# Moving the pair index and gate weight work of each four-tile group one slot earlier on ScalarE and VectorE, with the matching waits on the row ring

A Trainium2 kernel in raw Bass, reviewed for correctness before it was run.

## The reference

~~~python
import numpy as np
import jax
import jax.numpy as jnp
def _softmax(x, axis=-1):
    return jax.nn.softmax(x, axis=axis)
def _gelu(x):
    return jax.nn.gelu(x, approximate=True)
def _silu(x):
    return jax.nn.silu(x)
def _sigmoid(x):
    return jax.nn.sigmoid(x)
def _layernorm(x, axis=-1, eps=1e-05):
    m = jnp.mean(x, axis=axis, keepdims=True)
    v = jnp.var(x, axis=axis, keepdims=True)
    return (x - m) / jnp.sqrt(v + eps)
def _scatter_add(tgt, idx, src, axis=0):
    return tgt.at[idx].add(src)
def _segment_sum(src, seg, n):
    return jax.ops.segment_sum(src, seg, n)
kernel_name = 'mk_sandwich_d1_jaxref_r8_a56e11'
def setup_inputs(seed: int=0):
    np.random.seed(seed)
    _w = jnp.asarray
    def _L0_attn_setup():
        import jax, jax.numpy as jnp
        import numpy as np
        DIM = 128
        BATCH = 4
        SEQ = 512
        key = jax.random.key(seed)
        ks = jax.random.split(key, 5)
        s = 1.0 / np.sqrt(DIM)
        x = jax.random.normal(ks[0], (BATCH, SEQ, DIM), dtype=jnp.float32)
        W_in = jax.random.uniform(ks[1], (DIM, DIM), jnp.float32, -s, s)
        b_in = jax.random.uniform(ks[2], (DIM,), jnp.float32, -s, s)
        W_out = jax.random.uniform(ks[3], (DIM, DIM), jnp.float32, -s, s)
        b_out = jax.random.uniform(ks[4], (DIM,), jnp.float32, -s, s)
        decay = jnp.float32(0.25)
        mix = jnp.float32(0.5)
        return {'x': x, 'W_in': W_in, 'b_in': b_in, 'W_out': W_out, 'b_out': b_out, 'decay': decay, 'mix': mix}
    _L0_attn_in = _L0_attn_setup()
    def _L0_ffn_setup():
        import jax, jax.numpy as jnp
        import numpy as np
        E = 8
        TOPK = 2
        D = 128
        F = 512
        B, S = (2, 64)
        def _gmm(x, W, expert_onehot):
            return jnp.einsum('te,td,edf->tf', expert_onehot, x, W)
        key = jax.random.key(seed)
        k1, k2, k3, k4, k5 = jax.random.split(key, 5)
        scale_d = 1.0 / np.sqrt(D)
        scale_f = 1.0 / np.sqrt(F)
        return {'inputs': jax.random.normal(k1, (B, S, D), jnp.float32), 'gate_kernel': jax.random.normal(k2, (D, E), jnp.float32) * scale_d, 'w0': jax.random.normal(k3, (E, D, F), jnp.float32) * scale_d, 'w1': jax.random.normal(k4, (E, D, F), jnp.float32) * scale_d, 'wo': jax.random.normal(k5, (E, F, D), jnp.float32) * scale_f}
    _L0_ffn_in = _L0_ffn_setup()
    _d = {'L0_attn_x': _L0_attn_in['x'], 'L0_attn_W_in': _L0_attn_in['W_in'], 'L0_attn_b_in': _L0_attn_in['b_in'], 'L0_attn_W_out': _L0_attn_in['W_out'], 'L0_attn_b_out': _L0_attn_in['b_out'], 'L0_attn_decay': _L0_attn_in['decay'], 'L0_attn_mix': _L0_attn_in['mix'], 'L0_ffn_gate_kernel': _L0_ffn_in['gate_kernel'], 'L0_ffn_w0': _L0_ffn_in['w0'], 'L0_ffn_w1': _L0_ffn_in['w1'], 'L0_ffn_wo': _L0_ffn_in['wo']}
    _x0 = _d['L0_attn_x']
    _d['L0_attn_x'] = jax.random.normal(jax.random.fold_in(jax.random.key(seed), 1), (8, 512, 128), dtype=_x0.dtype)
    del _x0
    return _d
def reference(L0_attn_x, L0_attn_W_in, L0_attn_b_in, L0_attn_W_out, L0_attn_b_out, L0_attn_decay, L0_attn_mix, L0_ffn_gate_kernel, L0_ffn_w0, L0_ffn_w1, L0_ffn_wo):
    def _L0_attn_ref(x, W_in, b_in, W_out, b_out, decay, mix):
        import jax, jax.numpy as jnp
        import numpy as np
        DIM = 128
        BATCH = 4
        SEQ = 512
        shifted = jnp.pad(x, ((0, 0), (1, 0), (0, 0)))[:, :-1]
        inp = mix * x + (1.0 - mix) * shifted
        h = jax.nn.relu(jnp.einsum('bsd,ed->bse', inp, W_in) + b_in)
        def step(state, h_t):
            state = state * decay + h_t
            return (state, state)
        h_t_major = jnp.swapaxes(h, 0, 1)
        _, states = jax.lax.scan(step, jnp.zeros((x.shape[0], x.shape[2]), x.dtype), h_t_major)
        states = jnp.swapaxes(states, 0, 1)
        return jnp.einsum('bsd,ed->bse', states, W_out) + b_out
    def _L0_ffn_ref(inputs, gate_kernel, w0, w1, wo):
        import jax, jax.numpy as jnp
        import numpy as np
        E = 8
        TOPK = 2
        D = 128
        F = 512
        B, S = (2, 64)
        def _gmm(x, W, expert_onehot):
            return jnp.einsum('te,td,edf->tf', expert_onehot, x, W)
        dtype = inputs.dtype
        gate_logits = jnp.einsum('bsd,de->bse', inputs, gate_kernel)
        weights, selected_experts = jax.lax.top_k(gate_logits, TOPK)
        weights = jax.nn.softmax(weights.astype(jnp.float32), axis=-1).astype(dtype)
        inputs_2d = jnp.reshape(inputs, (-1, D))
        flat_sel = jnp.ravel(selected_experts)
        sort_idx = jnp.argsort(flat_sel)
        rep = jnp.repeat(inputs_2d, TOPK, axis=0)
        sorted_hidden = jnp.take(rep, sort_idx, axis=0)
        T = flat_sel.shape[0]
        group_sizes = jnp.zeros((E,), jnp.int32).at[flat_sel].add(1)
        expert_ids = jnp.repeat(jnp.arange(E), group_sizes, total_repeat_length=T)
        onehot = jax.nn.one_hot(expert_ids, E, dtype=dtype)
        layer_1 = _gmm(sorted_hidden, w0, onehot)
        layer_2 = _gmm(sorted_hidden, w1, onehot)
        intermediate = jax.nn.silu(layer_1) * layer_2
        layer_3 = _gmm(intermediate, wo, onehot)
        unsort = jnp.take(layer_3, jnp.argsort(sort_idx), axis=0)
        combined = unsort * jnp.ravel(weights)[:, None]
        out = jnp.sum(combined.reshape(-1, TOPK, D), axis=1)
        return out.reshape(inputs.shape).astype(dtype)
    x = L0_attn_x
    x = x + _layernorm(_L0_attn_ref(_layernorm(x, axis=-1), L0_attn_W_in, L0_attn_b_in, L0_attn_W_out, L0_attn_b_out, L0_attn_decay, L0_attn_mix), axis=-1)
    x = x + _layernorm(_L0_ffn_ref(_layernorm(x, axis=-1), L0_ffn_gate_kernel, L0_ffn_w0, L0_ffn_w1, L0_ffn_wo), axis=-1)
    return x
_drawn_inputs = setup_inputs
def setup_inputs(seed=0):
    import zlib
    import numpy as np
    out = dict(_drawn_inputs(seed))
    spreads = {}
    factors = {}
    for name, (base, spread) in spreads.items():
        noise = np.random.default_rng([zlib.crc32(name.encode()), seed]).standard_normal(out[name].shape)
        drawn = base * np.exp(spread * noise) if base else spread * noise
        out[name] = jnp.asarray(drawn.astype(out[name].dtype))
    for name, factor in factors.items():
        out[name] = (out[name] * factor).astype(out[name].dtype)
    return out
~~~

## The kernel before

This version passed the check below.

Parts that the change does not touch are left out, as marked.

~~~python
from contextlib import ExitStack
import concourse.bass as bass
from concourse import mybir
F32 = mybir.dt.float32
BF16 = mybir.dt.bfloat16
I32 = mybir.dt.int32
U32 = mybir.dt.uint32
ALU = mybir.AluOpType
ACT = mybir.ActivationFunctionType
AX = mybir.AxisListType
P = 128
B, S, D = 8, 512, 128
E, F, K = 8, 512, 2
T = B * S
G = S // P
FC = F // P
EPS = 1e-5
REGION = T + P
ROW = D + 3
TILES = T * K // P + E - 1
SPARE = TILES - T * K // P
NO_PAIR = 2 * K * T
WCOLS = E * F
W_CHUNKS = WCOLS // D
BIAS_ROWS = 96
STEP = 8
PHASES = B - 1
EARLY_TILES = STEP * 3 // 2 - (E - 1)
FULL_TILES = STEP * (PHASES - 1)
LAST_TILES = TILES - FULL_TILES
FIRST_OLD_TILES = FULL_TILES + STEP
OLD_TILES = FULL_TILES + STEP + E - 1
CLASSES = 3
ROUNDS = range(PHASES - 1)
RING = 16
Y_SLOTS = 4
ROWS = 3
REST = 6
X_LOADS = 5
PAIRS = 4
ROOT2, ROOT3 = 3, 3
GROUPS = ((0, 2), (2, 4), (4, 6), (6, 7), (7, 8))
SD_GROUPS = ((0, 2), (2, 4), (4, 6), (6, 7), (7, 8))
def sandwich_kernel(nc, x_in, w_in_in, b_in_in, w_out_in, b_out_in, decay_in, mix_in,
                    gate_in, w0_in, w1_in, wo_in, out):
    ctx = ExitStack()
    with ctx:
        def sb(name, shape, dt=F32):
            return ctx.enter_context(nc.sbuf_tensor("sb_" + name, shape, dt))
        def sem(name):
            return ctx.enter_context(nc.semaphore(name))
        def pair(name, shape, dt=F32):
            return [sb(f"{name}{n}", shape, dt) for n in range(2)]
        expert_rows = nc.dram_tensor("expert_rows", [E * REGION + SPARE * P, ROW], F32)
        pair_rows = nc.dram_tensor("pair_rows", [T * K, D], F32)
# ... lines 56 to 132 left out
        skipped = sb("skipped", [P, LAST_TILES])
        tile_expert = sb("tile_expert", [P, TILES])
        tile_chunk_i = sb("tile_chunk_i", [P, TILES], I32)
        tile_row_i = sb("tile_row_i", [P, TILES], I32)
        pad_start_i = sb("pad_start_i", [P, E], I32)
        taken_rows = sb("taken_rows", [P, RING, ROW])
        y_rows = [sb(f"y_rows{n}", [P, D]) for n in range(Y_SLOTS)]
        not_first = sb("not_first", [P, PAIRS])
        tanh_gap, signed = pair("tanh_gap", [P, PAIRS]), sb("signed", [P, PAIRS])
        y_weight = pair("y_weight", [P, PAIRS])
        y_pair = pair("y_pair", [P, PAIRS], I32)
        xeT = pair("xeT", [P, P])
        silu, gated = pair("silu", [P, F]), pair("gated", [P, F])
# ... lines 146 to 159 left out
        bank = [ctx.enter_context(nc.psum_tensor(f"bank{n}", [P, 512], F32)) for n in range(8)]
# ... lines 161 to 184 left out
        s_b, s_table = sem("table_step"), sem("table")
        names_c = ("w0_now w1_now xeT_ps xeT l1_ps l2_ps silu gated y_ps y not_first y_pair "
                   "tanh signed y_weight")
        c = {n: sem("c_" + n) for n in names_c.split()}
        s_rows_in = [sem(f"tile_in{n}") for n in range(RING)]
        s_y_sent = [sem(f"y_sent{n}") for n in range(Y_SLOTS)]
        names_d = "out_end m stats mv sd rs nm normed normed_here normed_end out x1"
        d = {n: sem("d_" + n) for n in names_d.split()}
        s_pairs_in = [sem(f"pairs_in{n}") for n in range(len(GROUPS))]
        s_half_in = [sem(f"half_in{n}") for n in range(2)]
        s_out = sem("out_written")
        def wait(eng, s, value):
            if value > 0:
                eng.wait_ge(s, value)
        def wait_apart(eng, s, value):
            eng.wait_ge(s, value).then_inc(s_apart, 1)
        EARLY_SENDS = 16 * K * G // 2
        def sent_by(b):
            return 16 * K * G * (b // ROWS + 1) - (EARLY_SENDS if b % ROWS == 1 else 0)
        def first_tile(p):
            return (0, EARLY_TILES)[p] if p < 2 else STEP * (p - 1)
        def tiles_of_phase(p):
            return range(first_tile(p), first_tile(p + 1) if p < PHASES else TILES)
        def x_tile(b, j):
            return x[:, b * G + j, :]
        def sums(n):
            return half_of_pairs(n // G, 0)[:, n % G, :]
        def slots():
            for t in range(TILES + 5):
                yield t // STEP, t % STEP, t
        def is_tile(t):
            return 0 <= t < TILES
        def is_batch(b):
            return 0 <= b < B
        block = ctx.enter_context(nc.Block())
        @block.sync
        def _(sp):
            tokens = x_in.rearrange("b (j p) d -> p (b j) d", p=P)
            def load_x(n, first, end):
                sp.dma_start(x[:, first * G:end * G],
                             tokens[:, first * G:end * G]).then_inc(s_x[n], 16)
            def load_w(n, w):
                sp.dma_start(w_raw[:, n * WCOLS:(n + 1) * WCOLS].rearrange(
                    "p (e f) -> p e f", e=E), w.rearrange("e d f -> d e f")
                             ).then_inc(s_w_in[n], 16)
            load_x(0, 0, 1)
            sp.dma_start(gate[:], gate_in).then_inc(s_small, 16)
            sp.dma_start(b_rows[:], b_out_in.rearrange("(o n) -> o n", o=1).broadcast_to(
                [BIAS_ROWS, D])).then_inc(s_bias_in, 16)
            load_x(1, 1, 2)
            load_x(2, 2, 3)
            sp.wait_ge(s_small, 16 * 6)
            load_w(0, w0_in)
            load_x(3, 3, 4)
            load_w(1, w1_in)
            load_x(4, 4, B)
            sp.dma_start(w_raw[:, 2 * WCOLS:].rearrange("p (e c n) -> p e c n", e=E, c=FC),
                         wo_in.rearrange("e (c p) n -> p e c n", p=P)).then_inc(s_w_in[2], 16)
            def load_tile(t):
                first = sp.value_load(tile_row_i[0:1, t:t + 1], min_val=0,
                                      max_val=E * REGION + (SPARE - 1) * P)
                sp.dma_start(taken_rows[:, t % RING, :],
                             expert_rows[bass.ds(first, P), :]).then_inc(s_rows_in[t % RING], 16)
            for p in range(PHASES + 1):
                if p == PHASES:
                    sp.wait_ge(a["count"], B)
                    for e in range(E):
                        first = sp.value_load(pad_start_i[0:1, e:e + 1], min_val=e * REGION,
                                              max_val=e * REGION + T)
                        sp.dma_start(expert_rows[bass.ds(first, P), :],
                                     pad_row[:]).then_inc(s_pads, 16)
                sp.wait_ge(s_table, p + 1)
                if p == 0:
                    sp.wait_ge(s_early_sent, EARLY_SENDS)
                for b in range(max(0, p - ROWS + 1), p + 1):
                    sp.wait_ge(s_sent[b % ROWS], sent_by(b))
                if p == PHASES:
                    sp.wait_ge(s_pads, 16 * E)
                    sp.wait_ge(s_spare, 16 * SPARE)
                for t in tiles_of_phase(p):
                    wait(sp, c["y_pair"], (t - RING) // PAIRS + 1)
                    load_tile(t)
            def wait_sent(tiles):
                for n in range(Y_SLOTS):
                    sp.wait_ge(s_y_sent[n], 16 * len(range(n, tiles, Y_SLOTS)))
            pairs = pair_rows[:].rearrange("(b p n) d -> p b (n d)", b=B, p=P)
            results = out.rearrange("b (j p) d -> p b j d", p=P)
            def load_pairs(g):
                first, end = GROUPS[g]
                sp.dma_start(pairs_of(first, end).rearrange("p (b n) -> p b n", b=end - first),
                             pairs[:, first:end]).then_inc(s_pairs_in[g], 16)
            def load_half(n):
                cols = pair_cols // 2
                first = pairs_in[B - 1][:, n * cols:(n + 1) * cols]
                sp.dma_start(first, pairs[:, B - 1, n * cols:(n + 1) * cols]
                             ).then_inc(s_half_in[n], 16)
            def write_out(g):
                first, end = GROUPS[g]
                sp.dma_start(results[:, first:end],
                             x[:, first * G:end * G].rearrange("p (b j) d -> p b j d", j=G)
                             ).then_inc(s_out, 16)
            def write_half(n):
                sp.dma_start(results[:, B - 1, 2 * n:2 * n + 2],
                             x[:, (B - 1) * G + 2 * n:(B - 1) * G + 2 * n + 2]
                             ).then_inc(s_out, 16)
            wait_sent(FIRST_OLD_TILES)
            for g in range(3):
                load_pairs(g)
            wait_sent(OLD_TILES)
            load_pairs(3)
            sp.wait_ge(d["out"], 2)
            write_out(0)
            wait_sent(TILES)
            load_half(0)
            load_half(1)
            sp.wait_ge(s_half_in[1], 16)
            sp.wait_ge(d["out"], 5)
            write_out(3)
            sp.wait_ge(d["out"], 6)
            write_out(1)
            sp.wait_ge(d["out"], 7)
            write_out(2)
            sp.wait_ge(d["out_end"], 1)
            write_half(1)
            sp.wait_ge(d["out_end"], 2)
            write_half(0)
            sp.wait_ge(s_out, 16 * (len(GROUPS) + 1))
        @block.gpsimd
        def _(pool):
            pool.memset(ident[:], 0.0)
            pool.memset(before_b[:], 1.0)
            pool.memset(ones_f[:], 1.0)
            pool.memset(ones_b[:], 1.0)
            pool.memset(pad_row[:], 0.0).then_inc(s_pool_step, 1)
            pool.wait_ge(s_pool_step, 1)
            pool.affine_select(out=ident[:], in_=ident[:], compare_op=ALU.not_equal, fill=1.0,
                               base=0, pattern=[[-1, P]], channel_multiplier=1)
            pool.affine_select(out=before_b[:], in_=before_b[:], compare_op=ALU.is_gt, fill=0.0,
                               base=0, pattern=[[1, P]], channel_multiplier=-1)
            pool.memset(pad_row[:, D:D + 1], float(NO_PAIR))
            pool.iota(expert_i[:], pattern=[[1, E]], base=0, channel_multiplier=0)
            pool.iota(token2_i[:].rearrange("p (b j) -> p b j", b=B),
                      pattern=[[K * S, B], [K, G]], base=0, channel_multiplier=K * G)
            pool.iota(tile_i[:], pattern=[[P, LAST_TILES]], base=0,
                      channel_multiplier=0).then_inc(s_pool_const, 1)
            pool.wait_ge(s_pool_const, 1)
            for n in range(SPARE):
                first = E * REGION + n * P
                pool.dma_start(expert_rows[first:first + P, :], pad_row[:]).then_inc(s_spare, 16)
            def late_power(k, late, b, mv, sd, rs):
                pool.wait_ge(a[f"mv{k}"], b + 1)
                pool.tensor_tensor(sd[:], mv[:, :, 1], eps[:].broadcast_to([P, G]),
                                   ALU.add).then_inc(a[f"late{k}"], 1)
                pool.wait_ge(a[f"late{k}"], late + 1)
                pool.tensor_tensor(rs[:], sd[:], minus_half[:].broadcast_to([P, G]),
                                   ALU.pow).then_inc(a[f"late_rs{k}"], 1)
# ... lines 341 to 349 left out
            def send_row(b, n):
                if not is_batch(b):
                    return
                j, k = n // K, n % K
# ... lines 354 to 360 left out
            def send_y(t):
                if not is_tile(t):
                    return
                slot, group = t % Y_SLOTS, t // PAIRS
                if t % PAIRS == 0:
                    wait_apart(pool, c["y_pair"], group + 1)
                wait_apart(pool, c["y"], t + 1)
                pool.indirect_dma_start(
                    pair_rows[:, :],
                    bass.IndirectOffsetOnAxis(
                        ap=y_pair[group % 2][:, t % PAIRS:t % PAIRS + 1], axis=0),
                    y_rows[slot][:], None, bounds_check=T * K - 1,
                    oob_is_err=False).then_inc(s_y_sent[slot], 16)
# ... lines 374 to 409 left out
        def _(act):
# ... lines 411 to 449 left out
                    if b >= ROWS:
                        act.wait_ge(s_sent[b % ROWS], sent_by(b - ROWS))
                    if b == ROWS + 1:
                        act.wait_ge(s_early_sent, EARLY_SENDS)
                    act.activation(to[:, :, D], token2_f[:, b * G:(b + 1) * G], ACT.Copy)
                    act.wait_ge(a["nm3"], b + 1)
                for j in range(first, end):
                    last = act.activation(to[:, j, 0:D], x_tile(b, j), ACT.Identity,
                                          scale=rs3[n][:, j:j + 1], bias=nm3[n][:, j:j + 1])
                if end == G:
                    last.then_inc(a["xn2"], 1)
            def turned(b):
                act.wait_ge(a["xn2T_ps"], b + 1)
                act.activation(xn2T[b % 2], p_second(b)[:], ACT.Copy).then_inc(a["xn2T"], 1)
            def a_slot(k, s, part):
                b1, b2 = k + 4, k + 3
                if part == 0:
                    if s == 2 and is_batch(b1):
                        shift(b1)
                    elif s == 4 and is_batch(b1):
                        relu(b1)
                    elif s == 5 and is_batch(b2):
                        turned(b2)
                    elif s == 6 and is_batch(b1 + 1):
                        normalise1(b1 + 1, 1, 2)
                elif part == 1:
                    if s == 3 and is_batch(b2):
                        normalise3(b2, 0, 1)
                    elif s == 4 and is_batch(b2):
                        normalise3(b2, 3, 4)
                    elif s == 6 and is_batch(b1 + 1):
                        normalise1(b1 + 1, 2, 3)
                else:
                    if s == 3 and is_batch(b2):
                        normalise3(b2, 1, 3)
                    elif s == 5 and is_batch(b1 + 1):
                        normalise1(b1 + 1, 0, 1)
                    elif s == 6 and is_batch(b1 + 1):
                        normalise1(b1 + 1, 3, 4)
            def first_part(t):
                if is_tile(t):
                    act.wait_ge(c["xeT_ps"], t + 1)
                    act.activation(xeT[t % 2][:], p_xeT[:, 0:P], ACT.Copy).then_inc(c["xeT"], 1)
            def gate_curve(t):
                if is_tile(t):
                    act.wait_ge(c["l1_ps"], t + 1)
                    act.activation(silu[t % 2][:], p_l1[:], ACT.Silu).then_inc(c["silu"], 1)
            chunks = {}
            def chunk_of(t):
                if not is_tile(t):
                    return
                if t == 0:
                    act.wait_ge(s_w_in[0], 16)
                for p in range(PHASES + 1):
                    if t == first_tile(p):
                        act.wait_ge(s_table, p + 1)
                chunks[t] = act.value_load(tile_chunk_i[0:1, t:t + 1], min_val=0,
                                           max_val=(E - 1) * FC)
            def fetch_w0(t):
                if not is_tile(t):
                    return
                act.activation(w0_now[t % 2][:].rearrange("p (c f) -> p c f", f=D),
                               w_raw_chunks[:, bass.ds(chunks[t], FC), :],
                               ACT.Copy).then_inc(c["w0_now"], 1)
            def take_y(t):
                if is_tile(t):
                    act.wait_ge(c["y_ps"], t + 1)
                    wait(act, s_y_sent[t % Y_SLOTS], 16 * (t // Y_SLOTS))
                    group = t // PAIRS
                    if t % PAIRS == 0:
                        wait_apart(act, c["y_weight"], group + 1)
                    act.activation(y_rows[t % Y_SLOTS][:], p_y[t % 2][:, 0:D], ACT.Copy,
                                   scale=y_weight[group % 2][:, t % PAIRS:t % PAIRS + 1]
                                   ).then_inc(c["y"], 1)
            def tanh_of_gaps(t):
                if not is_tile(t) or (t % PAIRS != PAIRS - 1 and t != TILES - 1):
                    return
                first, group = t - t % PAIRS, t // PAIRS
                n, ring = t + 1 - first, first % RING
                act.activation(tanh_gap[group % 2][:, 0:n], taken_rows[:, ring:ring + n, D + 2],
                               ACT.Tanh, scale=0.5).then_inc(c["tanh"], 1)
            def normalise4(g, b, first, end):
                if first == 0:
                    act.wait_ge(d["nm"], g + 1)
                for n in range(b * G + first, b * G + end):
                    last = act.activation(sums(n), sums(n), ACT.Identity,
                                          scale=rs4[:, n:n + 1], bias=nm4[:, n:n + 1])
                if end == G:
                    last.then_inc(d["normed"], 1)
            def root_last():
                last = slice((B - 1) * G, B * G)
                act.wait_ge(d["mv"], B)
                act.activation(sd4[:, last], mv4[:, last, 1], ACT.Sqrt,
                               bias=eps[:]).then_inc(d["sd"], 1)
            def normalise_last():
                act.wait_ge(d["nm"], len(SD_GROUPS))
                for n in range((B - 1) * G, (B - 1) * G + G // 2):
                    last = act.activation(sums(n), sums(n), ACT.Identity,
                                          scale=rs4[:, n:n + 1], bias=nm4[:, n:n + 1])
                last.then_inc(d["normed_end"], 1)
            root(1, 0, mv1, sd1)
            normalise1(0, 0, G)
            shift(0)
            root(1, 1, mv1, sd1)
            normalise1(1, 0, G)
            relu(0)
            shift(1)
            root(1, 2, mv1, sd1)
            normalise1(2, 0, G)
            root(2, 0, mv2, sd2)
            relu(1)
            root(3, 0, mv3, sd3)
            shift(2)
            normalise3(0, 0, G)
            turned(0)
            root(2, 1, mv2, sd2)
            relu(2)
            root(3, 1, mv3, sd3)
            normalise3(1, 0, G)
            turned(1)
            root(1, 3, mv1, sd1)
            root(1, 4, mv1, sd1)
            root(2, 2, mv2, sd2)
            normalise1(3, 0, G)
            shift(3)
            root(3, 2, mv3, sd3)
            normalise3(2, 0, G)
            root(1, 5, mv1, sd1)
            turned(2)
            relu(3)
            act.activation(unused[:], eps[:], ACT.Silu)
            normalise1(4, 0, G)
            chunk_of(0)
            fetch_w0(0)
            for k, s, t in slots():
                first_part(t)
                take_y(t - 4)
                tanh_of_gaps(t)
                a_slot(k, s, 0)
                chunk_of(t + 1)
                gate_curve(t - 1)
                fetch_w0(t + 1)
                a_slot(k, s, 1)
                a_slot(k, s, 2)
                if t == FIRST_OLD_TILES + 11:
                    normalise4(0, 0, 0, 2)
                elif t == FIRST_OLD_TILES + 12:
                    normalise4(0, 0, 2, G)
                elif t == FIRST_OLD_TILES + 13:
                    normalise4(0, 1, 0, 2)
                elif t == FIRST_OLD_TILES + 14:
                    normalise4(0, 1, 2, G)
            normalise4(1, 2, 0, G)
            normalise4(1, 3, 0, G)
# ... lines 604 to 608 left out
        def _(dve):
# ... lines 610 to 672 left out
            def offset1(b):
                inverse(1, b, REST, sd1, rs1)
                wait(dve, a["xn1"], b - 1)
                minus_mean_over_sd(nm1[b % 2][:], b, mv1, rs1).then_inc(a["nm1"], 1)
            def rest_sums(first, end):
# ... lines 678 to 830 left out
            def experts_of_tiles(p):
                n, tiles = len(tiles_of_phase(p)), tiles_of_phase(p)
                dve.wait_ge(s_b, done["past"])
                done["expert"] = signal(dve.tensor_reduce(
                    tile_expert[:, tiles.start:tiles.stop], past[:, 0:n, 0:E], axis=AX.X, op=ALU.add))
                done["past_skip"] = signal(dve.tensor_tensor(
                    past_skip[:, 0:n, 0:E], past[:, 0:n, 0:E],
                    skip[:, None, :].broadcast_to([P, n, E]), ALU.mult))
            def rows_skipped(p):
# ... lines 840 to 843 left out
                dve.tensor_scalar(tile_chunk_i[:, tiles.start:tiles.stop],
                                  tile_expert[:, tiles.start:tiles.stop], float(E - 1),
                                  float(FC), ALU.min, ALU.mult)
            def rows_of_tiles(p):
# ... lines 848 to 899 left out
            def class_of_tiles(classes, tiles):
                w, n = classes * E, len(tiles)
                dve.wait_ge(s_b, done["past"])
                done["class"] = signal(dve.tensor_reduce(
                    tile_expert[:, tiles.start:tiles.stop], past[:, 0:n, 0:w], axis=AX.X,
                    op=ALU.add))
                done["past_skip"] = signal(dve.tensor_tensor(
                    past_skip[:, 0:n, 0:w], past[:, 0:n, 0:w],
                    skip_c[:, None, 0:w].broadcast_to([P, n, w]), ALU.mult))
            def class_skipped(classes, tiles):
# ... lines 910 to 913 left out
                if classes == CLASSES:
                    dve.tensor_scalar(third_class[:, 0:n], tile_expert[:, tiles.start:tiles.stop],
                                      float(2 * E), float(-E), ALU.is_ge, ALU.mult)
                done["second"] = signal(dve.tensor_scalar(
                    second_class[:, 0:n], tile_expert[:, tiles.start:tiles.stop], float(E),
                    float(-E), ALU.is_ge, ALU.mult))
            def class_rows(classes, p):
                tiles, n = tiles_of_phase(p), len(tiles_of_phase(p))
                experts = tile_expert[:, tiles.start:tiles.stop]
                dve.wait_ge(s_b, done["second"])
                done["expert"] = signal(dve.tensor_tensor(
# ... lines 925 to 1004 left out
                        full_tiles(p)
                elif s == 0 and k == 0:
                    residual(b2)
                elif s == 0:
                    if has2:
                        residual(b2)
                elif s == 1 and part == 0:
                    if has2:
                        sums3(b2)
                elif s == 1:
                    if has2:
                        mean_var(3, b2, mv3, stats3)
                    if table:
                        expert_ends(p)
                elif s == 2 and part == 0:
                    if table:
                        experts_past(p)
                elif s == 2:
                    if has1:
                        mix_rows(b1)
                elif s == 3 and part == 0:
                    if has2:
                        offset3(b2)
                elif s == 3:
                    if table:
                        experts_of_tiles(p)
                elif s == 4 and part == 0:
                    if table:
                        rows_skipped(p)
                elif s == 4:
                    if has1:
                        scan(b1)
                elif s == 5 and part == 0:
                    if table:
                        rows_of_tiles(p)
                elif s == 5:
                    if table:
                        use_tiles(p)
                elif s == 6 and part == 0:
                    if has2:
                        top(b2)
                elif s == 6:
                    if has2:
                        choose(b2)
                elif s == 7 and part == 0:
                    if has1:
                        sums2(b1)
                else:
                    if has1:
                        mean_var(2, b1, mv2, stats2)
                    if has2:
                        put(b2)
            def times_gate_curve(t):
                if is_tile(t):
                    dve.wait_ge(c["silu"], t + 1)
                    dve.wait_ge(c["l2_ps"], t + 1)
                    dve.tensor_tensor(gated[t % 2][:], p_l2[:], silu[t % 2][:],
                                      ALU.mult).then_inc(c["gated"], 1)
            chunks = {}
            def chunk_of(t):
                if not is_tile(t):
                    return
                if t == 0:
                    dve.wait_ge(s_w_in[1], 16)
                for p in range(PHASES + 1):
                    if t == first_tile(p):
                        dve.wait_ge(s_table, p + 1)
                chunks[t] = dve.value_load(tile_chunk_i[0:1, t:t + 1], min_val=0,
                                           max_val=(E - 1) * FC)
            def fetch_w1(t):
                if not is_tile(t):
                    return
                dve.tensor_copy(w1_now[t % 2][:].rearrange("p (c f) -> p c f", f=D),
                                w_raw_chunks[:, bass.ds(chunks[t] + W_CHUNKS, FC), :]).then_inc(c["w1_now"], 1)
            def pairs_of_tiles(t):
                if not is_tile(t) or (t % PAIRS != PAIRS - 1 and t != TILES - 1):
                    return
                first, group = t - t % PAIRS, t // PAIRS
                n, ring = t + 1 - first, first % RING
                for old in range(first - 2 * PAIRS, first - PAIRS):
                    wait(dve, s_y_sent[old % Y_SLOTS], 16 * (old // Y_SLOTS + 1))
                dve.tensor_tensor(not_first[:, 0:n], taken_rows[:, ring:ring + n, D + 1],
                                  tile_expert[:, first:t + 1],
                                  ALU.not_equal).then_inc(c["not_first"], 1)
                dve.wait_ge(c["not_first"], group + 1)
                dve.tensor_tensor(y_pair[group % 2][:, 0:n], not_first[:, 0:n],
                                  taken_rows[:, ring:ring + n, D],
                                  ALU.add).then_inc(c["y_pair"], 1)
                dve.wait_ge(c["tanh"], group + 1)
                dve.scalar_tensor_tensor(
                    out=signed[:, 0:n], in0=not_first[:, 0:n], scalar=-0.5,
                    in1=tanh_gap[group % 2][:, 0:n], op0=ALU.add,
                    op1=ALU.mult).then_inc(c["signed"], 1)
                dve.wait_ge(c["signed"], group + 1)
                dve.tensor_scalar(y_weight[group % 2][:, 0:n], signed[:, 0:n], 0.5, None,
                                  ALU.add).then_inc(c["y_weight"], 1)
            def sum_pairs(g, b):
                dve.wait_ge(s_pairs_in[g], 16)
                dve.tensor_tensor(half_of_pairs(b, 0), half_of_pairs(b, 0), half_of_pairs(b, 1),
                                  ALU.add).then_inc(d["m"], 1)
            def stats_of(b):
                dve.wait_ge(d["m"], b + 1)
                for n in range(b * G, (b + 1) * G):
                    last = dve.bn_stats(stats4[:, n, :], sums(n))
                last.then_inc(d["stats"], 1)
            def sum_half(n):
                dve.wait_ge(s_half_in[n], 16)
                sums_now, others = (half_of_pairs(B - 1, k)[:, n * 2:n * 2 + 2] for k in (0, 1))
                dve.tensor_tensor(sums_now, sums_now, others, ALU.add).then_inc(d["m"], 1)
            def stats_of_half(h):
                dve.wait_ge(d["m"], B + h)
                for n in range((B - 1) * G + 2 * h, (B - 1) * G + 2 * h + 2):
                    last = dve.bn_stats(stats4[:, n, :], sums(n))
                if h == 1:
                    last.then_inc(d["stats"], 1)
            def aggregate(b):
                dve.wait_ge(d["stats"], b + 1)
                for n in range(b * G, (b + 1) * G):
                    last = dve.bn_aggr(mv4[:, n, :], stats4[:, n, :])
                last.then_inc(d["mv"], 1)
            def offset(g):
                first, end = SD_GROUPS[g]
                dve.wait_ge(d["rs"], g + 1)
                dve.scalar_tensor_tensor(out=nm4[:, first * G:end * G],
                                         in0=mv4[:, first * G:end * G, 0], scalar=-1.0,
                                         in1=rs4[:, first * G:end * G], op0=ALU.mult,
                                         op1=ALU.mult).then_inc(d["nm"], 1)
            def normalise4(g, b, first, end):
                dve.wait_ge(d["nm"], g + 1)
                for n in range(b * G + first, b * G + end):
                    last = dve.tensor_scalar(sums(n), sums(n), rs4[:, n:n + 1], nm4[:, n:n + 1],
                                             ALU.mult, ALU.add)
                last.then_inc(d["normed_here"], 1)
            def one_over_last():
                last = slice((B - 1) * G, B * G)
                dve.wait_ge(d["sd"], len(SD_GROUPS))
                dve.reciprocal(rs4[:, last], sd4[:, last]).then_inc(d["rs"], 1)
            def add(b):
                dve.tensor_tensor(x[:, b * G:(b + 1) * G], x[:, b * G:(b + 1) * G],
                                  half_of_pairs(b, 0), ALU.add).then_inc(d["out"], 1)
            def add_normed(b):
                dve.wait_ge(d["normed"], b + 1)
                add(b)
            def add_here(b):
                dve.wait_ge(d["normed_here"], b - 4)
                add(b)
            def add_last(j):
                return dve.tensor_tensor(
                    x[:, (B - 1) * G + j:(B - 1) * G + j + 2],
                    x[:, (B - 1) * G + j:(B - 1) * G + j + 2],
                    half_of_pairs(B - 1, 0)[:, j:j + 2], ALU.add)
            def table_start(p):
                full_tiles(p)
                expert_ends(p)
                experts_past(p)
            def table_end(p):
                experts_of_tiles(p)
                rows_skipped(p)
# ... lines 1163 to 1310 left out
        def _(pe):
# ... lines 1312 to 1316 left out
            def turn1(b):
                pe.wait_ge(a["xn1"], b + 1)
                wait(pe, a["x1"], before_in(p_first, b) + 1)
                for j in range(G):
                    last = pe.transpose(p_first(b)[:, j * P:(j + 1) * P], xn1[b % 2][:, j, :],
# ... lines 1322 to 1342 left out
            def turn2(b):
                pe.wait_ge(a["xn2"], b + 1)
                wait(pe, a["count"], before_in(p_second, b) + 1)
                for j in range(G):
                    last = pe.transpose(p_second(b)[:, j * P:(j + 1) * P], row[b % ROWS][:, j, 0:D],
# ... lines 1348 to 1390 left out
            def turn_tile(t):
                if is_tile(t):
                    pe.wait_ge(s_rows_in[t % RING], 16 * (t // RING + 1))
                    pe.transpose(p_xeT[:, 0:P], taken_rows[:, t % RING, 0:D],
                                 ident[:]).then_inc(c["xeT_ps"], 1)
            def layer(to, x, w):
# ... lines 1397 to 1401 left out
            def chunk_of(t):
                if is_tile(t):
                    for p in range(PHASES + 1):
                        if t == first_tile(p):
# ... lines 1406 to 1408 left out
            def two_layers(t):
                if not is_tile(t):
                    return
                n = t % 2
                pe.wait_ge(c["w0_now"], t + 1)
                wait(pe, c["silu"], t)
                layer(p_l1, xeT[n][:], w0_now[n]).then_inc(c["l1_ps"], 1)
                pe.wait_ge(c["w1_now"], t + 1)
                wait(pe, c["gated"], t)
                layer(p_l2, xeT[n][:], w1_now[n]).then_inc(c["l2_ps"], 1)
            def last_layer(t):
                if not is_tile(t):
                    return
                if t == 0:
# ... lines 1423 to 1426 left out
                pe.wait_ge(c["gated"], t + 1)
                wait(pe, c["y"], t - 1)
                for n in range(FC):
                    wo = w_raw_chunks[:, bass.ds(chunks[t] + (2 * W_CHUNKS + n), 1), :]
# ... lines 1431 to 1462 left out
            for k, s, t in slots():
                if is_tile(t - 1):
                    pe.wait_ge(c["xeT"], t)
                turn_tile(t)
# ... lines 1467 to 1474 left out
_INS = ["L0_attn_x", "L0_attn_W_in", "L0_attn_b_in", "L0_attn_W_out", "L0_attn_b_out",
        "L0_attn_decay", "L0_attn_mix", "L0_ffn_gate_kernel", "L0_ffn_w0", "L0_ffn_w1",
        "L0_ffn_wo"]
def kernel(**inputs):
# ... lines 1479 to 1484 left out
    for name in _INS:
        array = np.ascontiguousarray(inputs[name]).reshape(np.shape(inputs[name]) or (1,))
        arrays["in_" + name] = array
        args.append(nc.dram_tensor("in_" + name, array.shape, _mybir.dt.from_np(array.dtype),
                                   kind="ExternalInput").ap())
    out = nc.dram_tensor("out_dram", (B, S, D), F32, kind="ExternalOutput").ap()
# ... lines 1491 to 1494 left out
~~~

## The change

Each group of four expert tiles needs its pair indices and softmax weights before ScalarE can scale the group's first output. The change computes them one slot sooner: `tanh_of_gaps(t)` and `pairs_of_tiles(t)` now serve the group whose last tile is `t + 1`. Both wait directly for that tile's row DMA instead of relying on earlier PE work. The sync engine now frees ring slots on `y_weight`, the last step of the group, so the tanh read is finished before a slot is loaded again.

~~~diff
--- before.py
+++ after.py
@@ -261,9 +261,9 @@
                 if p == PHASES:
                     sp.wait_ge(s_pads, 16 * E)
                     sp.wait_ge(s_spare, 16 * SPARE)
                 for t in tiles_of_phase(p):
-                    wait(sp, c["y_pair"], (t - RING) // PAIRS + 1)
+                    wait(sp, c["y_weight"], (t - RING) // PAIRS + 1)
                     load_tile(t)
             def wait_sent(tiles):
                 for n in range(Y_SLOTS):
                     sp.wait_ge(s_y_sent[n], 16 * len(range(n, tiles, Y_SLOTS)))
@@ -521,12 +521,14 @@
                     act.activation(y_rows[t % Y_SLOTS][:], p_y[t % 2][:, 0:D], ACT.Copy,
                                    scale=y_weight[group % 2][:, t % PAIRS:t % PAIRS + 1]
                                    ).then_inc(c["y"], 1)
             def tanh_of_gaps(t):
-                if not is_tile(t) or (t % PAIRS != PAIRS - 1 and t != TILES - 1):
+                last = t + 1
+                if not is_tile(last) or (last % PAIRS != PAIRS - 1 and last != TILES - 1):
                     return
-                first, group = t - t % PAIRS, t // PAIRS
-                n, ring = t + 1 - first, first % RING
+                first, group = last - last % PAIRS, last // PAIRS
+                n, ring = last + 1 - first, first % RING
+                act.wait_ge(s_rows_in[last % RING], 16 * (last // RING + 1))
                 act.activation(tanh_gap[group % 2][:, 0:n], taken_rows[:, ring:ring + n, D + 2],
                                ACT.Tanh, scale=0.5).then_inc(c["tanh"], 1)
             def normalise4(g, b, first, end):
                 if first == 0:
@@ -1076,16 +1078,18 @@
                     return
                 dve.tensor_copy(w1_now[t % 2][:].rearrange("p (c f) -> p c f", f=D),
                                 w_raw_chunks[:, bass.ds(chunks[t] + W_CHUNKS, FC), :]).then_inc(c["w1_now"], 1)
             def pairs_of_tiles(t):
-                if not is_tile(t) or (t % PAIRS != PAIRS - 1 and t != TILES - 1):
+                last = t + 1
+                if not is_tile(last) or (last % PAIRS != PAIRS - 1 and last != TILES - 1):
                     return
-                first, group = t - t % PAIRS, t // PAIRS
-                n, ring = t + 1 - first, first % RING
+                first, group = last - last % PAIRS, last // PAIRS
+                n, ring = last + 1 - first, first % RING
+                dve.wait_ge(s_rows_in[last % RING], 16 * (last // RING + 1))
                 for old in range(first - 2 * PAIRS, first - PAIRS):
                     wait(dve, s_y_sent[old % Y_SLOTS], 16 * (old // Y_SLOTS + 1))
                 dve.tensor_tensor(not_first[:, 0:n], taken_rows[:, ring:ring + n, D + 1],
-                                  tile_expert[:, first:t + 1],
+                                  tile_expert[:, first:last + 1],
                                   ALU.not_equal).then_inc(c["not_first"], 1)
                 dve.wait_ge(c["not_first"], group + 1)
                 dve.tensor_tensor(y_pair[group % 2][:, 0:n], not_first[:, 0:n],
                                   taken_rows[:, ring:ring + n, D],
~~~

## The check

The check is the build for the chip, then a run in the instruction-level simulator with its race detector on. The run must end, and the outputs must be finite and agree with the reference within bounds. The ways it can end:

A. it passes
B. a data race: two accesses to the same memory (SBUF, PSUM or DRAM) that nothing orders, a PSUM bank conflict among them
C. a semaphore race: a wait that different increments can meet, or an increment or clear that is not ordered with a wait and can change what the wait sees
D. deadlock or hang: instructions wait on each other for ever, whether the build finds the cycle, the simulator stops, or the run times out
E. NaN or inf turns up in an output or on the way
F. wrong values: finite, but they differ from the reference by more than the check allows
G. a read of memory that was never written or still holds another tile's data, or an access out of bounds
H. the build refuses the kernel: no space, an operand or instruction that the hardware rules do not allow, or a check of the builder such as low-precision accumulation
I. the chip stops the program with an error

## The review, before the run

**Group boundaries.** TILES = 71 and PAIRS = 4, so `last` takes 3, 7, …, 67 and finally 70. Slot 69 gives `last = 70`, `first = 68`, `n = 3`. Slot 70 gives 71, which `is_tile` rejects. There are 18 groups before and after, so the counts of `tanh`, `y_pair` and `y_weight` do not change. A group starts at a multiple of 4 and the ring has 16 slots, so no slice wraps. Safe.

**DMA write to new reads.** ScalarE has run `first_part(t)`, which waits `c["xeT_ps"], t + 1`, so tiles up to `t` have landed. The new `s_rows_in[last % RING]` wait covers tile `t + 1` at its full count of 16. VectorE has the same wait. Its earlier tiles are covered by the preceding gate, because l2 of tile t-1 follows `turn_tile(t)` on PE. Safe.

**Small double buffers.**
- `tanh_gap[g % 2]`: by slot 4g, `take_y(4g-4)` has waited for `y_weight` g, so group g-2 was consumed. Safe.
- `y_weight` and `y_pair`: the `s_y_sent` loop still waits for all of group g-2. Safe.

**Progress.** From tile 8 on, phases start at multiples of 8, and tiles 3 and 7 are not the first of their phase. `last` therefore never needs a table that tile `t` did not need. Its load waits on a group four groups older. No cycle found.

**Row ring, write after read.** This place deserves the least trust. Slot `last % RING` of `taken_rows` has three readers: VectorE, the tanh on ScalarE, and `pe.transpose(p_xeT[:, 0:P], taken_rows[:, t % RING, 0:D], ...)`. The only per-tile guard on the next load is `wait(sp, c["y_weight"], (t - RING) // PAIRS + 1)`. It has to imply that all three are finished.

In the old code the PE read was covered indirectly. VectorE handled a group ending at L after the gate of L-1. It cannot have been after the gate of L, because `take_y(L-3)` precedes `gate_curve(L)` on ScalarE and needs that group's `y_weight`. The wait for `l2_ps` of tile L-1 implied `turn_tile(L)`, since PE turns tile L first in the slot whose top waits for `xeT` of L-1.

Now the same call handles `last = L + 1`, still behind only the gate of L-1. That proves `turn_tile(L)` and nothing about `turn_tile(L + 1)`. The tanh branch adds no more: at slot L, ScalarE has waited only for `xeT_ps` of tile L. The `s_y_sent` waits reach back to tile `last - 8`. The new `s_rows_in` waits prove that data arrived, not that PE read it.

With numbers: group 12 holds tiles 48 to 51. In slot 50, VectorE and ScalarE finish it and `y_weight` reaches 13. Sync then passes the waits for tiles 64 to 67, and `load_tile(67)` writes slot 3. PE's transpose of tile 51 reads slot 3 in PE slot 51, and no semaphore chain connects it to that load. Tile 67 is inside the last phase (48 to 70), so no `s_table` wait intervenes. Tiles 23 and 7 form the same pair earlier.

Waiting on `y_weight` covers the tanh reader and leaves the PE reader open. DMA latency probably lets PE read first in simulated time, so the numbers may still be right. A detector that follows semaphore order should still report the pair. A wait on `xeT_ps` for tile `t - RING` before the load would close it.

**Semaphore values.** PE's own `s_rows_in` wait may now see the next load's increment. The two loads are ordered with each other through `y_weight`, so the threshold stays unambiguous.

**Numerics, shapes and build.** The arithmetic and operand widths are unchanged. `tile_expert[:, first:last + 1]` matches `n` columns.

Chances: A 15%, B 74%, C 5%, D 2%, E 0.5%, F 1.5%, G 1%, H 0.5%, I 0.5%.

Forecast: B

## The result

The version failed with a data race.

~~~text
RaceCondition: Single-core race (core 0)
WRITE(sb_taken_rows) without proper synchronization with prior op READ(sb_taken_rows) which is PE instruction #753, but this WRITE is only synchronized with PE instructions through #748. The current op is SDMA packets on HWDGE queue of SP (qSPDynamicHW) engines 0,1,2,3,4,5,6,7,8,9,10,11,12,13,14,15 (#75 on engine 0).
Prior Instruction I-9360 :  PE Matmult wait:S[tile_in11]>=48 out=[dt.float32@bank0_set:[[512, 128], [1, 128]]] in=[dt.float32@sb_ident_set:[[128, 128], [1, 128]], dt.float32@sb_taken_rows_set+1441:[[2096, 128], [1, 128]]] start_tensor_calc=True stop_tensor_calc=True is_transpose=True tile_size=(128, 128) tile_position=(0, 0)  update:S[c_xeT_ps]++1
Current Instruction I-1091 :  SP DMACopy out=[dt.float32@sb_taken_rows_set+1441:[[2096, 128], [1, 131]], R64[SP_bcreg0_lo:SP_bcreg0_hi]] in=[dt.float32@expert_rows_set:R[SP_tmp_1089][[131, 128], [1, 131]], R64[SP_bcreg0_lo:SP_bcreg0_hi]] queue=qSPDynamicHW mode=Copy oob_is_err=True cce_op=AluOpType.bypass single_packet=False ant_dge_precooked=True  update:S[tile_in11]+=16
~~~

## The repair

A later version passed the same check. Against the failing version:

~~~diff
--- before.py
+++ after.py
@@ -257,18 +257,19 @@
                 if p == 0:
                     sp.wait_ge(s_early_sent, EARLY_SENDS)
                 for b in range(max(0, p - ROWS + 1), p + 1):
                     sp.wait_ge(s_sent[b % ROWS], sent_by(b))
                 if p == PHASES:
                     sp.wait_ge(s_pads, 16 * E)
                     sp.wait_ge(s_spare, 16 * SPARE)
                 for t in tiles_of_phase(p):
                     wait(sp, c["y_weight"], (t - RING) // PAIRS + 1)
+                    wait(sp, c["xeT"], t - RING + 1)
                     load_tile(t)
             def wait_sent(tiles):
                 for n in range(Y_SLOTS):
                     sp.wait_ge(s_y_sent[n], 16 * len(range(n, tiles, Y_SLOTS)))
             pairs = pair_rows[:].rearrange("(b p n) d -> p b (n d)", b=B, p=P)
             results = out.rearrange("b (j p) d -> p b j d", p=P)
             def load_pairs(g):
                 first, end = GROUPS[g]
                 sp.dma_start(pairs_of(first, end).rearrange("p (b n) -> p b n", b=end - first),
~~~

## Why

The fault lies in `last = t + 1` in both `tanh_of_gaps` and `pairs_of_tiles`, and in a wait that does not make up for it. `last = t + 1` in `pairs_of_tiles` makes VectorE finish a group one slot earlier. `wait(sp, c["y_weight"], (t - RING) // PAIRS + 1)` is still the only wait in front of each ring load inside a phase. That wait has to stand for every reader of the slot, and `pe.transpose(p_xeT[:, 0:P], taken_rows[:, t % RING, 0:D], ...)` is one of them.

The message can be counted out. Offset 1441 is 11 × 131 with ROW = 131, so the slot is 11. The transpose waits `S[tile_in11]>=48`; `16 * (t // RING + 1)` = 48 gives t // 16 = 2, hence tile 43. The only later load into slot 11 is tile 59, since 75 exceeds the last tile, 70.

Tile 59 waits for `y_weight` ≥ (59 − 16) // 4 + 1 = 11, which means group 10, tiles 40 to 43. VectorE now completes that group in its call with t = 42. The call waits `s_rows_in[last % RING]`, so tile 43 has arrived. Nothing there says that PE has read it.

In slot 42 ScalarE has waited for `xeT_ps` only up to tile 42, and runs `gate_curve(41)`. The signal sync follows therefore reaches PE work before `turn_tile(43)`. The tool says the same: the read is PE instruction #753 and the write is ordered only through #748. Four instructions lie between, which would fit the FC = 4 matmuls of one `last_layer`, but the order of the PE loop body is left out.

Before the change, group 10 was handled at t = 43. The gate before it then implied the l2 of tile 42, which PE issues after turning tile 43. This indirect order covered the PE read, and that version passed.

The repair adds `wait(sp, c["xeT"], t - RING + 1)`. For tile 59 it asks for `xeT` ≥ 44. ScalarE raises `xeT` for tile 43 only after `act.wait_ge(c["xeT_ps"], t + 1)`, and the transpose itself raises `xeT_ps`. The load now follows the end of the read. That is a real cure: the order holds whatever the timing, and the read of tile 43 needs nothing from the load of tile 59. For tiles 0 to 15 the value is zero or less and the helper skips the wait.

The `y_weight` line stays in the repair and is not the cure. It follows VectorE's reads and, through `c["tanh"]`, ScalarE's. The new `s_rows_in` waits order the load before the early reads; they say nothing about releasing the slot.

By the same count the last tile of each group of four is the exposed one; its three companions are covered by the l2 of tile 41 and its like. Loads 63 over 47 and 67 over 51 have the same shape, but the report names only 59 over 43, so for them this is not run. Why no pair before 59 is named is not settled. Waits on `s_table` and `s_sent` stand before each phase's loads and may order the earlier ones; the lines that signal the tables are left out. The run also does not show whether the outputs would have been wrong.

## On a chip

It could do harm: the page "Trainium Architecture — The Big Picture" calls unsynchronised concurrent access by independent engines a real hazard. If the load of tile 59 landed before PE read tile 43, PE would transpose the wrong tokens and the output could be wrong, and nothing in the printed code would report it. Whether the timing ever allows that is not shown; only the checker's report is.

## The review in hindsight

The forecast and the cause were right. The deciding step was to list all three readers of a `taken_rows` slot and ask of each what `y_weight` proves: "That proves `turn_tile(L)` and nothing about `turn_tile(L + 1)`." The review also saw that the new wait in the same line covers the tanh reader and not PE's, and that `s_rows_in` proves arrival and not reading. Its suggested wait on `xeT_ps` names the event that the repair reaches through `xeT`, one engine later.

One claim was not checked: "Tiles 23 and 7 form the same pair earlier." The tool named 59 over 43 and no earlier pair. The review ruled out an intervening `s_table` wait only for tile 67. Tile 23 belongs to phase 3 (tiles 16 to 23), whose loads stand behind `sp.wait_ge(s_table, p + 1)`, and that wait may already order the read of tile 7. The lines that would decide it are left out above, so the pair should have been marked doubtful. The worked example, 67 over 51, has the same shape as the reported pair but comes eight tiles later.

## What to carry to other kernels

When work that frees a buffer slot is moved earlier, list every reader of the slot and ask what the freeing semaphore still proves about each one. A reader may have been covered only because the old place of the signal came after other work. A wait for the data's arrival does not replace a wait for its last read. Let the refill wait, for each reader, on a signal that the reader raises when its read of that same tile is complete, or on one that follows that signal.
